# A change to a kernel

A Trainium2 kernel in raw Bass. Each change is traced through the code before it is run; then its result is given, and at the end why.

## The inputs

The reference program's inputs, by name, type and shape:

~~~text
L0_attn_x: float32 [8, 1024, 512]
L0_attn_Wq: float32 [512, 512]
L0_attn_bq: float32 [512]
L0_attn_Wk: float32 [512, 512]
L0_attn_bk: float32 [512]
L0_attn_Wv: float32 [512, 512]
L0_attn_bv: float32 [512]
L0_attn_Wo: float32 [512, 512]
L0_attn_bo: float32 [512]
L0_attn_Wq_lsr: float32 [16, 32, 32]
L0_attn_Wk_lsr: float32 [16, 32, 32]
L0_ffn_norm_weight: float32 [512]
L0_ffn_router_weight: float32 [16, 512]
L0_ffn_router_bias: float32 [16]
L0_ffn_fc1_weight: float32 [16, 2048, 512]
L0_ffn_fc1_bias: float32 [16, 2048]
L0_ffn_fc2_weight: float32 [16, 512, 2048]
L0_ffn_fc2_bias: float32 [16, 512]
~~~

## The kernel

This version passes the check below. Parts that the changes do not touch are left out, as marked.

~~~python
from contextlib import ExitStack
import numpy as np
import concourse.bass as bass
from concourse import mybir
F32 = mybir.dt.float32
F32R = mybir.dt.float32r
BF16 = mybir.dt.bfloat16
I32 = mybir.dt.int32
U32 = mybir.dt.uint32
ALU = mybir.AluOpType
ACT = mybir.ActivationFunctionType
AX = mybir.AxisListType
P = 128
D = 512
DC = D // P
HEADS = 16
DH = 32
HG = P // DH
GROUPS = HEADS // HG
T = 1024
TT = T // P
HALF = 512
# ... lines 23 to 28 stand in the diff
QT = HALF // P
Q_STRIPS = (HI, LO, HI)
K_STRIPS = (HI, HI, LO)
MAX_STRIP = 96
def raw(ap):
    return ap.bitcast(F32)
def plain(eng, semaphore, value, passed):
    eng.wait_ge(semaphore, value)
    eng.sem_inc(passed, 1)
def build_weights(nc, w, scratch, keep):
    with ExitStack() as ctx:
        sb = lambda name, shape, dt=F32: ctx.enter_context(nc.sbuf_tensor(name, shape, dt))
        sem = lambda name: ctx.enter_context(nc.semaphore(name))
        lq = sb("lq_blocks", [P, GROUPS, P])
        lk = sb("lk_blocks", [P, GROUPS, P])
        fold = sb("fold", [P, GROUPS, P])
        wq = sb("wq_rows", [P, GROUPS, D])
        wqf = sb("wq_folded", [P, GROUPS, DC, P])
        wk = sb("wk_cols", [P, DC, GROUPS, P])
        wv = sb("wv_cols", [P, DC, D])
        parts = sb("qk_parts", [P, GROUPS, 4, DC, P], F32R)
        bq = sb("bq_cols", [P, GROUPS])
        bv = sb("bv_cols", [P, GROUPS])
        bv_wide = sb("bv_wide", [P, GROUPS, P])
        bo = sb("bo_rows", [P, D])
        ones = sb("setup_ones", [P, P])
        ps_fold = ctx.enter_context(nc.psum_tensor("ps_fold", [P, GROUPS, P], F32))
        ps_wq = ctx.enter_context(nc.psum_tensor("ps_wq", [P, GROUPS, DC * P], F32))
        ps_bias = ctx.enter_context(nc.psum_tensor("ps_bias", [P, HALF], F32))
        ps_bo = ctx.enter_context(nc.psum_tensor("ps_bo", [P, D], F32))
        zeroed, blocks_in, in_q, in_rest = sem("zeroed"), sem("blocks_in"), sem("in_q"), sem("in_rest")
        fold_mm, folded, wq_mm, bias_done = sem("fold_mm"), sem("folded"), sem("wq_mm"), sem("bias_done")
        copied, split_hi, split_lo, stored = sem("copied"), sem("split_hi"), sem("split_lo"), sem("stored")
# ... lines 62 to 90 left out
        def _(pe):
            pe.wait_ge(blocks_in, 16 * 2 * HG)
            for g in range(GROUPS):
                mm = pe.matmul(ps_fold[:, g, :], lq[:, g, :], lk[:, g, :], start=True, stop=True)
            mm.then_inc(fold_mm, 1)
            pe.wait_ge(folded, 1)
            pe.wait_ge(in_q, 32)
            for g in range(GROUPS):
                for c in range(DC):
                    mm = pe.matmul(ps_wq[:, g, c * P:(c + 1) * P], wq[:, g, c * P:(c + 1) * P], fold[:, g, :],
                                   start=True, stop=True)
                mm.then_inc(wq_mm, 1)
            for g in range(GROUPS):
                mm = pe.matmul(ps_bias[:, g:g + 1], fold[:, g, :], bq[:, g:g + 1], start=True, stop=True)
            mm.then_inc(bias_done, 1)
            pe.wait_ge(wide, 2)
            pe.wait_ge(in_rest, 64)
            for c in range(DC):
                mm = pe.matmul(ps_bo[:], bv_wide[:, c, :], keep["wo"][:, c, :], start=(c == 0), stop=(c == DC - 1))
            mm.then_inc(bo_mm, 1)
        @block.vector
        def _(dve):
# ... lines 113 to 136 left out
            dve.tensor_tensor(keep["bo"][:], ps_bo[:], bo[:], ALU.add).then_inc(split_lo, 1)
# ... lines 138 to 141 left out
def attend_steps():
    return [(hh, j, max(0, j * P - hh * HALF)) for hh in range(2) for j in range(4 * hh + 4)]
def max_steps():
    out = []
    for h in range(HG):
        out += [(h, it, it, 0, (it + 1) * P) for it in range(4)]
        out += [(h, it, it, 0, HALF) for it in range(4, TT)]
        out += [(h, it + 4, it, HALF, (it + 1) * P - HALF) for it in range(4, TT)]
# ... lines 150 to 153 left out
RING = 3
# ... lines 155 to 207 left out
def plan_lead():
    g, m = GROUPS - AHEAD, len(max_steps())
    order = [("proj", g, i) for i in range(4)] + [("v", 0), ("v", 1)]
    fill = [("v", t) for t in range(2, TT)]
    for i in range(4):
        fill.insert(2 * i + 1, ("proj", g + 1, i))
    done = 0
    for n, item in enumerate(fill):
        order.append(item)
        share = m * (n + 1) // len(fill)
# ... lines 218 to 223 left out
        order += plan_slot(g)
    return order + plan_tail()
def build_attention(nc, w, x_dram, xT_dram, x1_dram, table, logits_dram, scratch, keep, NB):
    with ExitStack() as ctx:
        sb = lambda name, shape, dt=F32: ctx.enter_context(nc.sbuf_tensor(name, shape, dt))
        ps = lambda name, shape, dt=F32: ctx.enter_context(nc.psum_tensor(name, shape, dt))
        sem = lambda name: ctx.enter_context(nc.semaphore(name))
        xs = sb("x_parts", [P, 2, DC, T], F32R)
        wqk = sb("wqk_group", [P, 4, DC, P], F32R)
        nat = sb("natural", [P, 4, T])
        q_ops = sb("q_operands", [P, 2, HG, T], F32R)
        k_ops = sb("k_operands", [P, 2, HG, T], F32R)
        v = sb("v_rows", [P, TT, D])
        y = sb("y_cols", [P, GROUPS, T])
        probs = sb("probs", [P, PROB_BUFS, 2, HALF])
        mx = sb("max_slots", [P, HG, 12])
        mrow = sb("row_max", [P, HG, TT])
        mneg = sb("minus_max", [HG * TT, 2, P], F32R)
        den = sb("denominators", [P, HALF])
        xres = sb("x_residual", [P, 2, D])
        x1, xn = probs[:, 0], probs[:, 1]
        xnT = probs[:, 2:4].rearrange("p a b (c n) -> p (a b) c n", c=DC)
        stats = sb("ln_stats", [P, TT, 6])
        mv = sb("ln_mv", [P, 2, 2])
        std = sb("ln_std", [P, 2, 2])
        rstd = sb("ln_rstd", [P, 2, 2])
        rinv = sb("rms_inverse", [P, 2])
        eps = sb("eps_tile", [P, 2])
        warm = sb("exp_table", [P, 1])
        nw = sb("norm_weight", [P, D])
        rw = sb("router_weight", [P, DC, DH])
        rb = sb("router_bias", [P, 1])
# ... lines 256 to 263 stand in the diff
        db = ps("den_bank", [P, HALF])
        bank_full = [sem(f"bank{k}_full") for k in range(RING)]
        bank_free = [sem(f"bank{k}_free") for k in range(RING)]
        masked = sem("masked")
        consts, strip_zero, strips_filled, own_zeros, ident_ready = sem("consts"), sem("strip_zero"), sem("strips_filled"), sem("own_zeros"), sem("ident_ready")
        x_in, x_split, w_in = sem("x_in"), sem("x_split"), sem("w_in")
        x_hi = sem("x_hi")
        hi_ready, first_hi = sem("hi_ready"), sem("first_hi")
        sp_passed, pool_passed, dve_passed = sem("sp_passed"), sem("pool_passed"), sem("dve_passed")
        strips_sent = [sem(f"strips_sent{h}") for h in range(HG)]
        st_full, exp_done, pv_done, normed = sem("st_full"), sem("exp_done"), sem("pv_done"), sem("normed")
        y_drained, den_drained, rden_ready = sem("y_drained"), sem("den_drained"), sem("rden_ready")
        mx_joined, mneg_hi, m_sent = sem("mx_joined"), sem("mneg_hi"), sem("m_sent")
        res_in, x1_out = [sem(f"res_in{r}") for r in range(2)], [sem(f"x1_out{r}") for r in range(2)]
        bo_added, summed, stats_ready, mv_ready, std_ready, rstd_ready, x1_ready = (
            sem("bo_added"), sem("summed"), sem("stats_ready"), sem("mv_ready"), sem("std_ready"),
# ... lines 280 to 286 stand in the diff
        batch = plan_batch()
        lead_in = plan_lead()
        uses_bank = lambda item: item[0] not in ("scores", "values", "sums", "invert")
        diagonal = [j * P >= hh * HALF for hh, j, _ in steps]
        N_DIAG = 2 * sum(diagonal)
        def masked_through(k):
            return 2 * sum(diagonal[:k + 1])
        def slot_of(k, pair):
            return (2 * k + pair + 2) % PROB_BUFS
        assert PROB_BUFS == 4 and (2 * NE) % PROB_BUFS == 0
        def ends_half(item):
            return item[0] == "sums" and steps[item[2]][1] == 4 * steps[item[2]][0] + 3
        def turns(order):
            at, seen, n, used = {}, {}, 0, [0] * RING
            for item in order:
                if item == ("out", 0):
                    n += 1
                if uses_bank(item):
                    seen[item] = list(used)
                    at[item] = (n % RING, used[n % RING])
                    used[n % RING] += 1
                    n += 1
            return at, seen, used
        lead_turns, lead_seen, lead_used = turns(lead_in)
        batch_turns, batch_seen, batch_used = turns(batch)
        last = [i for i in batch if not (i[0] == "v" or i[0] == "proj" and i[1] >= GROUPS - AHEAD
                                         or i[0] in ("max", "maxT") and i[1] == GROUPS - 1)]
        last_turns, last_seen, _ = turns(last)
        def scope(b, lead=False):
            if lead:
                return lead_in, lead_turns, [0] * RING
            off = [lead_used[k] + b * batch_used[k] for k in range(RING)]
            if b == NB - 1:
# ... lines 320 to 325 left out
        def await_parts(eng, passed, b, g, lead=False):
            _, at, off = scope(b, lead)
            for i in (2, 3):
                bank, turn = at[("proj", g, i)]
                plain(eng, bank_free[bank], off[bank] + turn + 1, passed)
# ... lines 331 to 335 left out
        def _(sp):
# ... lines 337 to 343 left out
            def strips(b, slot, lead=False, heads=range(HG)):
                g = (slot + AHEAD) % GROUPS
                if 0 in heads:
                    await_parts(sp, sp_passed, b, slot, lead)
                    if not lead:
                        plain(sp, st_full, (b * GROUPS + slot + 1) * NE * HG, sp_passed)
                for h in heads:
                    src = slice(DH * h, DH * h + DH)
                    for s in range(3):
                        dst = slice(DH * s, DH * s + DH)
                        sp.dma_start(raw(q_ops[dst, g % 2, h, :]), nat[src, Q_STRIPS[s], :]).then_inc(strips_sent[h], 16)
                        sp.dma_start(raw(k_ops[dst, g % 2, h, :]), nat[src, 2 + K_STRIPS[s], :]).then_inc(strips_sent[h], 16)
            def run(b):
                more = not (b == NB - 1)
                for slot in range(GROUPS - AHEAD):
                    strips(b, slot)
                    if more or slot + 1 < GROUPS - AHEAD:
                        load_w((slot + AHEAD + 1) % GROUPS)
# ... lines 362 to 374 left out
            def store_logits(b, half):
                _, at, off = scope(b)
                bank, turn = at[("logit", half)]
                plain(sp, bank_free[bank], off[bank] + turn + 1, sp_passed)
                for q in range(QT):
                    sp.dma_start(logits_dram[:, bass.ds(b * T + half * HALF + q * P, P)],
                                 logits[q * DH:q * DH + E_N, half, :]).then_inc(logits_out[half], 16)
            def store(b, t):
                sp.wait_ge(x1_ready, b * TT + t + 1)
                sp.dma_start(x1_dram[bass.ds(b * T + t * P, P), :], x1[:, t % 2]).then_inc(x1_out[t % 2], 16)
                sp.wait_ge(xn_ready, b * TT + t + 1)
                sp.dma_start(table[bass.ds(b * T + t * P, P), 0:D], xn[:, t % 2]).then_inc(xn_out[t % 2], 16)
            load_x(0, 0)
            load_w(0)
            sp.wait_ge(router_zeroed, 2)
            sp.dma_start(nw[:], w["norm"].rearrange("(a n) -> a n", a=1).to_broadcast([P, D])).then_inc(router_in, 16)
            with nc.allow_non_contiguous_dma(reason="small router weights"):
                sp.dma_start(rw[:, :, 0:E_N], w["rwT"].rearrange("(c p) e -> p c e", p=P)).then_inc(router_in, 16)
                for q in range(QT):
                    sp.dma_start(rb[q * DH:q * DH + E_N, :], w["rb"].rearrange("(e a) -> e a", a=1)).then_inc(router_in, 16)
            await_parts(sp, sp_passed, 0, GROUPS - 2, True)
            load_w(1)
            strips(0, GROUPS - 2, True)
            strips(0, GROUPS - 1, True)
            load_w(2)
            each_batch(sp, run)
            for r in range(2):
                sp.wait_ge(x1_out[r], 16 * TT // 2 * NB)
                sp.wait_ge(xn_out[r], 16 * TT // 2 * NB)
                sp.wait_ge(logits_out[r], 16 * QT * NB)
        @block.gpsimd
        def _(pool):
            pool.memset(rw[:], 0.0).then_inc(router_zeroed, 1)
            pool.memset(rb[:], 0.0).then_inc(router_zeroed, 1)
            pool.memset(eps[:, 0:1], EPS)
            pool.memset(eps[:, 1:2], EPS * EPS).then_inc(consts, 1)
            pool.memset(ones[:], 1.0).then_inc(consts, 1)
            pool.memset(ident[:], 0.0).then_inc(own_zeros, 1)
            pool.memset(mask_q[:], 0.0).then_inc(own_zeros, 1)
            pool.wait_ge(own_zeros, 2)
# ... lines 415 to 423 stand in the diff
                    ins = pool.tensor_tensor(xs[:, LO, c, :], nat[:, c, :], raw(xs[:, HI, c, :]), ALU.subtract)
                ins.then_inc(x_split, 1)
            def mask_probs(b, g, k, pair):
                c0 = steps[k][2]
                s = (b * GROUPS + g) * NE + k
                block = probs[:, slot_of(k, pair), :, c0:c0 + P]
                plain(pool, exp_done, HG * s + 2 * pair + 2 + SCORE_BANKS, pool_passed)
                pool.affine_select(out=block, in_=block, compare_op=ALU.is_ge, fill=0.0, base=0,
                                   pattern=[[0, 2], [1, P]], channel_multiplier=-1).then_inc(masked, 1)
            def normalise(b, g, hh):
                n = 2 * (b * GROUPS + g) + hh
                half = y[:, g, hh * HALF:(hh + 1) * HALF]
                plain(pool, y_drained, n + 1, pool_passed)
                pool.wait_ge(rden_ready, DEN_PIECES * (n + 1))
                pool.tensor_tensor(half, half, den[:], ALU.mult).then_inc(normed, 1)
            def run(b):
                order, _, _ = scope(b)
                more = not (b == NB - 1)
                for item in order:
                    if item[0] == "invert" and item[3] == DEN_PIECES - 1:
                        normalise(b, item[1], item[2])
                    if item[0] == "scores" and diagonal[item[2]] and item[3] % 2 == 1:
                        mask_probs(b, item[1], item[2], item[3] // 2)
                    if more and item[0] == "values" and item[1] == GROUPS - AHEAD and item[2] == X_LO_AT:
                        split_x(b + 1)
                    if item[0] != "out":
                        continue
                    for t in (0, 1) if item[1] == 0 else (item[1],) if item[1] > 1 else ():
                        pool.wait_ge(res_in[t % 2], 16 * (b * (TT // 2) + t // 2 + 1))
                        pool.tensor_tensor(xres[:, t % 2], xres[:, t % 2], keep["bo"][:], ALU.add).then_inc(bo_added, 1)
            pool.memset(den[:], 0.0).then_inc(normed, 1)
            pool.wait_ge(normed, 1)
            pool.memset(raw(k_ops[MAX_STRIP:P]), 0.0).then_inc(strip_zero, 1)
            pool.wait_ge(strip_zero, 1)
            pool.memset(raw(k_ops[MAX_STRIP:MAX_STRIP + 2]), 1.0).then_inc(strips_filled, 1)
            pool.wait_ge(strips_filled, 1)
            pool.memset(raw(q_ops[MAX_STRIP:P]), 0.0).then_inc(strips_filled, 1)
# ... lines 461 to 463 left out
        def _(pe):
            def take(bank, turn, off):
                pe.wait_ge(bank_free[bank], off + turn)
            def run(b, lead=False):
                order, at, off = scope(b, lead)
                nxt = 0 if lead else b * GROUPS + 1
                for item in order:
# ... lines 471 to 478 left out
                        continue
                    if kind == "sums":
                        if steps[item[2]][1] == 0:
                            pe.wait_ge(den_drained, 2 * (b * GROUPS + item[1]) + steps[item[2]][0])
                        weigh(item[2], db, lambda h, j: ones[:]).then_inc(pv_done, 1)
                        continue
                    bank, turn = at[item]
                    out = shared[:, bank, :]
                    if kind == "maxT":
                        pe.wait_ge(mx_joined, 2 if lead else 2 * (nxt + item[1] + 1))
                    take(bank, turn, off[bank])
                    if kind == "v":
                        t = item[1]
                        if t == 0:
                            pe.wait_ge(x_split, 2 if lead else 2 * (b + 2))
                        mm = product(out, [(xs[:, a, c, t * P:(t + 1) * P], keep["wv"][:, w, c, :])
                                           for a, w in ((HI, HI), (LO, HI), (HI, LO)) for c in range(DC)])
                        mm.then_inc(bank_full[bank], 1)
                    elif kind == "proj":
                        g, i = item[1], item[2]
                        if i == 0:
                            pe.wait_ge(w_in, 16 * (g - (GROUPS - AHEAD) + 1 if lead else b * GROUPS + g + AHEAD + 1))
                            if lead:
                                pe.wait_ge(x_split, 2)
                            elif g == GROUPS - AHEAD:
                                pe.wait_ge(x_split, 2 * (b + 2))
                        which, hh = i // 2, i % 2
                        mm = product(out, [(wqk[:, 2 * which + w, c, :], xs[:, a, c, hh * HALF:(hh + 1) * HALF])
                                           for a, w in ((HI, HI), (LO, HI), (HI, LO)) for c in range(DC)])
                        mm.then_inc(bank_full[bank], 1)
                    elif kind == "max":
                        g, (h, _, it, k0, n) = item[1], maxes[item[2]]
# ... lines 511 to 522 stand in the diff
                    elif kind == "out":
                        t = item[1]
                        if t % (TT // 2) == 0:
                            pe.wait_ge(normed, 2 * GROUPS * (b + 1) + t // (TT // 2))
                        mm = product(out, [(y[:, c, t * P:(t + 1) * P], keep["wo"][:, c, :]) for c in range(DC)])
                        mm.then_inc(bank_full[bank], 1)
                    elif kind == "turn":
                        t = item[1]
                        pe.wait_ge(xn_ready, b * TT + t + 1)
                        for c in range(DC):
                            mm = pe.transpose(out[:, c * P:(c + 1) * P], xn[:, t % 2, c * P:(c + 1) * P], ident[:])
                        mm.then_inc(bank_full[bank], 1)
                    elif kind == "logit":
                        other, then = at[("turn", QT * item[1] + QT - 1)]
                        pe.wait_ge(bank_free[other], off[other] + then + 1)
                        for c in range(DC):
                            for q in range(QT):
                                mm = pe.matmul(out[q * DH:(q + 1) * DH, 0:P], rw[:, c, :], xnT[:, q, c, :],
                                               start=(c == 0), stop=(c == DC - 1), tile_position=(0, q * DH))
                        mm.then_inc(bank_full[bank], 1)
            def product(out, pairs):
                for n, (a, c) in enumerate(pairs):
                    mm = pe.matmul(out, a, c, start=(n == 0), stop=(n == len(pairs) - 1))
                return mm
            def scores(b, g, k, h):
                hh, j, c0 = steps[k]
                buf = g % 2
                s = HG * ((b * GROUPS + g) * NE + k) + h
                if k == 0 and h == 0:
                    pe.wait_ge(m_sent, 32 * (b * GROUPS + g + 1))
                pe.wait_ge(exp_done, s + 1)
                pe.matmul(st[:, (HG * k + h) % SCORE_BANKS, c0:HALF], k_ops[:, buf, h, j * P:(j + 1) * P],
                          q_ops[:, buf, h, hh * HALF + c0:(hh + 1) * HALF], start=True, stop=True).then_inc(st_full, 1)
# ... lines 556 to 564 left out
            def weigh(k, bank, rows):
                hh, j, c0 = steps[k]
                for h in range(HG):
                    mm = pe.matmul(bank[h * DH:(h + 1) * DH, c0:HALF], rows(h, j),
                                   probs[:, slot_of(k, h // 2), h % 2, c0:HALF],
                                   start=(j == 0), stop=(j == 4 * hh + 3), tile_position=(0, h * DH))
                return mm
            pe.wait_ge(consts, N_CONSTS)
# ... lines 573 to 576 left out
        def _(act):
            def run(b, lead=False):
                order, at, off = scope(b, lead)
                for item in order:
# ... lines 581 to 595 left out
                    src = shared[:, bank, :]
                    if kind == "v":
                        act.wait_ge(bank_full[bank], off[bank] + turn + 1)
                        act.activation(v[:, item[1], :], src, ACT.Copy).then_inc(bank_free[bank], 1)
                    elif kind == "proj":
                        g, i = item[1], item[2]
                        which, hh = i // 2, i % 2
                        act.wait_ge(bank_full[bank], off[bank] + turn + 1)
# ... lines 604 to 613 left out
                        act.activation(nat[:, 2 * which + HI, hh * HALF:(hh + 1) * HALF].bitcast(F32R), src,
                                       ACT.Identity, bias=bias[:, gn:gn + 1]).then_inc(hi_ready, 1)
                    elif kind == "maxT":
                        act.wait_ge(bank_full[bank], off[bank] + turn + 1)
# ... lines 618 to 622 left out
                        act.activation(mneg[:, HI, :], src[0:HG * TT, 0:P], ACT.Copy, scale=-1.0).then_inc(mneg_hi, 1)
                        act.wait_ge(bank_free[bank], off[bank] + turn + 1)
                        dst = q_ops[:, (item[1] + 1) % 2]
                        for part in (HI, LO):
                            act.dma_start(raw(dst[MAX_STRIP + part:MAX_STRIP + part + 1, :, :]).rearrange(
                                "a h (t p) -> a (h t) p", p=P), raw(mneg[:, part, :])).then_inc(m_sent, 16)
                    elif kind == "out":
# ... lines 630 to 632 left out
                        act.activation(std[:, r, 1:2], mv[:, r, 1:2], ACT.Sqrt, bias=eps[:, 1:2], scale=1.0 + EPS
# ... lines 634 to 638 left out
                    elif kind == "turn":
                        act.wait_ge(bank_full[bank], off[bank] + turn + 1)
                        act.activation(xnT[:, item[1] % QT], src.rearrange("p (c n) -> p c n", c=DC), ACT.Copy
                                       ).then_inc(bank_free[bank], 1)
                    elif kind == "logit":
                        act.wait_ge(logits_out[item[1]], 16 * QT * b)
                        act.wait_ge(bank_full[bank], off[bank] + turn + 1)
                        act.activation(logits[:, item[1], :], src[:, 0:P], ACT.Identity, bias=rb[:, 0:1]
                                       ).then_inc(bank_free[bank], 1)
# ... lines 648 to 651 left out
            def drain(b, g, hh, k):
                act.wait_ge(pv_done, (b * GROUPS + g) * NE + k + 2)
                act.activation(y[:, g, hh * HALF:(hh + 1) * HALF], yb[:], ACT.Copy).then_inc(y_drained, 1)
            def exps(b, g, k, h):
# ... lines 656 to 663 left out
                act.activation(probs[:, slot_of(k, h // 2), h % 2, c0:HALF], st[:, (HG * k + h) % SCORE_BANKS, c0:HALF],
                               ACT.Exp, scale=SCALE).then_inc(exp_done, 1)
# ... lines 666 to 669 left out
            act.wait_ge(consts, N_CONSTS)
# ... lines 671 to 675 left out
        def _(dve):
            def run(b, lead=False):
                order, at, off = scope(b, lead)
                for item in order:
                    kind = item[0]
                    if kind == "invert":
                        invert(b, *item[1:])
                        continue
                    if kind == "scores" and b < NB - 1 and item[1] == GROUPS - AHEAD and item[2:] == X_LO_DVE_AT:
                        for c in range(X_LO_POOL, DC):
                            dve.wait_ge(x_hi, DC * b + c + 1)
                            ins = dve.tensor_tensor(xs[:, LO, c, :], nat[:, c, :], raw(xs[:, HI, c, :]), ALU.subtract)
                        ins.then_inc(x_split, 1)
                    if ends_half(item):
                        n = 2 * (b * GROUPS + item[1]) + steps[item[2]][0]
                        dve.wait_ge(pv_done, (b * GROUPS + item[1]) * NE + item[2] + 2)
                        dve.wait_ge(normed, n + 1)
                        dve.tensor_copy(den[:], db[:]).then_inc(den_drained, 1)
                    if not uses_bank(item):
                        continue
                    bank, turn = at[item]
                    src = shared[:, bank, :]
                    if kind == "proj":
                        g, i = item[1], item[2]
                        which, hh = i // 2, i % 2
                        n = 4 * (g - (GROUPS - AHEAD) if lead else b * GROUPS + g + AHEAD) + i
                        dve.wait_ge(hi_ready, n + 1)
                        gn = (g + AHEAD) % GROUPS
                        bias = (keep["bq"], keep["bk"])[which]
                        cols = slice(hh * HALF, (hh + 1) * HALF)
                        dve.scalar_tensor_tensor(out=nat[:, 2 * which + LO, cols].bitcast(F32R), in0=src,
                                                 scalar=bias[:, gn:gn + 1], in1=nat[:, 2 * which + HI, cols],
                                                 op0=ALU.add, op1=ALU.subtract
                                                 ).then_inc(bank_free[bank], 1)
# ... lines 710 to 717 stand in the diff
                            dve.wait_ge(bank_free[k], off[k] + before)
                        dve.tensor_copy(mrow[:, :, 0:4], mx[:, :, 0:4]).then_inc(mx_joined, 1)
                        dve.tensor_tensor(mrow[:, :, 4:8], mx[:, :, 4:8], mx[:, :, 8:12], ALU.max
                                          ).then_inc(mx_joined, 1)
                        dve.wait_ge(mneg_hi, n + 1)
                        dve.scalar_tensor_tensor(out=mneg[:, LO, :], in0=src[0:HG * TT, 0:P], scalar=-1.0,
                                                 in1=raw(mneg[:, HI, :]), op0=ALU.mult, op1=ALU.subtract
                                                 ).then_inc(bank_free[bank], 1)
                    elif kind == "out":
                        layer_norm(b, item[1], bank, off[bank] + turn, src)
            def invert(b, g, hh, piece):
                n = 2 * (b * GROUPS + g) + hh
                width = HALF // DEN_PIECES
                cols = slice(piece * width, (piece + 1) * width)
                dve.wait_ge(den_drained, n + 1)
                dve.reciprocal(den[:, cols], den[:, cols]).then_inc(rden_ready, 1)
            def layer_norm(b, t, bank, turn, src):
                n = b * TT + t
                r = t % 2
                dve.wait_ge(bank_full[bank], turn + 1)
                dve.wait_ge(bo_added, n + 1)
                dve.wait_ge(x1_out[r], 16 * (b * (TT // 2) + t // 2))
                dve.tensor_tensor(x1[:, r], src, xres[:, r], ALU.add).then_inc(summed, 1)
                dve.wait_ge(summed, n + 1)
                dve.bn_stats(stats[:, t, :], x1[:, r]).then_inc(bank_free[bank], 1)
                plain(dve, bank_free[bank], turn + 1, dve_passed)
                dve.bn_aggr(mv[:, r, :], stats[:, t, :]).then_inc(mv_ready, 1)
                dve.wait_ge(std_ready, n + 1)
                dve.reciprocal(rstd[:, r], std[:, r]).then_inc(rstd_ready, 1)
                dve.wait_ge(rstd_ready, n + 1)
                dve.tensor_tensor(rinv[:, r:r + 1], std[:, r, 0:1], rstd[:, r, 1:2], ALU.mult).then_inc(rinv_ready, 1)
                dve.tensor_scalar(x1[:, r], x1[:, r], mv[:, r, 0:1], rstd[:, r, 0:1], ALU.subtract, ALU.mult
                                  ).then_inc(x1_ready, 1)
                if t >= 2:
                    _, at, off = scope(b)
                    other, then = at[("turn", t - 2)]
                    dve.wait_ge(bank_full[other], off[other] + then + 1)
                dve.wait_ge(xn_out[r], 16 * (b * (TT // 2) + t // 2))
                dve.wait_ge(rinv_ready, n + 1)
                dve.wait_ge(x1_ready, n + 1)
                dve.scalar_tensor_tensor(out=xn[:, r], in0=x1[:, r], scalar=rinv[:, r:r + 1], in1=nw[:],
                                         op0=ALU.mult, op1=ALU.mult).then_inc(xn_ready, 1)
            for c in range(DC):
                dve.wait_ge(first_hi, c + 1)
# ... lines 762 to 767 stand in the diff
F_N = 2048
FC = F_N // P
BLK = 4
NBLK = FC // BLK
def build_selection(nc, table, logits_dram, list_dram, NB):
    N = NB * T
    CAP = N // E_N
    ROWS = E_N * NB
    NCH = N // P
    LO_N = 32
    HI_N = max(CAP // LO_N, 1)
    with ExitStack() as ctx:
        sb = lambda name, shape, dt=F32: ctx.enter_context(nc.sbuf_tensor(name, shape, dt))
        ps = lambda name, shape, dt=F32: ctx.enter_context(nc.psum_tensor(name, shape, dt))
        sem = lambda name: ctx.enter_context(nc.semaphore(name))
        logits = sb("s_logits", [E_N, N])
        ident = sb("s_ident", [P, P])
        same = sb("s_same_expert", [ROWS, E_N, NB])
        before = sb("s_earlier_sequence", [ROWS, E_N, NB])
        lg = sb("s_logits_tokens", [P, NCH, E_N])
        red = sb("s_red", [P, NCH])
        x = sb("s_x", [ROWS, T])
        xs = sb("s_x_signed", [ROWS, T])
        junk = sb("s_junk", [ROWS, T])
        gt = sb("s_above", [ROWS, T])
        eq = sb("s_equal", [ROWS, T])
        ones = sb("s_ones", [ROWS, T])
        scan = sb("s_scan", [ROWS, T])
        sel = sb("s_selected", [ROWS, T])
        pos = sb("s_place", [ROWS, T])
        small = sb("s_small", [ROWS, 16])
        bits = sb("s_bits", [ROWS, 3], I32)
        counts = sb("s_counts", [ROWS, 3])
# ... lines 801 to 825 left out
        ps_join = ps("s_ps_join", [HI_N, HALF])
        ps_list = ps("s_ps_list", [2 * HI_N, 2, HALF])
        consts, made, x_in, lg_full = sem("s_consts"), sem("s_made"), sem("s_x_in"), sem("s_lg_full")
# ... lines 829 to 868 left out
        def _(pool):
            pool.memset(ident[:], 0.0).then_inc(made, 1)
            pool.memset(same[:], 1.0).then_inc(made, 1)
            pool.iota(iota_i[:], pattern=[[1, LO_N], [0, NCH]], base=0, channel_multiplier=0).then_inc(made, 1)
            pool.iota(cid_i[:], pattern=[[1, NCH]], base=0, channel_multiplier=0).then_inc(made, 1)
            pool.iota(pid_i[:], pattern=[[0, 1]], base=0, channel_multiplier=1).then_inc(made, 1)
            pool.wait_ge(made, 5)
            pool.affine_select(out=ident[:], in_=ident[:], compare_op=ALU.not_equal, fill=1.0, base=0,
                               pattern=[[-1, P]], channel_multiplier=1).then_inc(consts, 1)
            pool.affine_select(out=same[:], in_=same[:], compare_op=ALU.is_ge, fill=0.0, base=0,
                               pattern=[[-NB, E_N], [0, NB]], channel_multiplier=1).then_inc(made, 1)
            pool.wait_ge(made, 6)
            pool.affine_select(out=same[:], in_=same[:], compare_op=ALU.is_ge, fill=0.0, base=NB - 1,
                               pattern=[[NB, E_N], [0, NB]], channel_multiplier=-1).then_inc(made, 1)
            pool.wait_ge(made, 7)
            pool.affine_select(out=before[:], in_=same[:], compare_op=ALU.is_gt, fill=0.0, base=0,
                               pattern=[[NB, E_N], [1, NB]], channel_multiplier=-1).then_inc(consts, 1)
            pool.memset(join[:], 0.0).then_inc(join_zero, 1)
            pool.wait_ge(join_zero, 1)
            pool.affine_select(out=join[:], in_=join[:], compare_op=ALU.not_equal, fill=1.0, base=0,
                               pattern=[[-1, HI_N]], channel_multiplier=1).then_inc(join_zero, 1)
            pool.wait_ge(join_zero, 2)
            pool.affine_select(out=join[:], in_=join[:], compare_op=ALU.not_equal, fill=float(P), base=-HI_N,
                               pattern=[[-1, HI_N]], channel_multiplier=1).then_inc(consts, 1)
        @block.scalar
        def _(act):
# ... lines 895 to 901 left out
            def run(it, last):
                for r in range(2):
                    act.wait_ge(rows_ready, 2 * it + r + 1)
                    await_twin(act, list_mm, it, r)
                    act.activation(oh_tok[:, r, 0], oh_row[:, r], ACT.Copy, scale=pid[:, 0:1]
# ... lines 907 to 912 left out
        def _(pe):
            pe.wait_ge(consts, 2)
            pe.wait_ge(logits_in, 16)
            for c in range(NCH):
                mm = pe.transpose(ps_lg[:, c, :], logits[:, c * P:(c + 1) * P], ident[0:E_N, 0:E_N])
            mm.then_inc(lg_full, 1)
# ... lines 919 to 931 left out
            pe.wait_ge(consts, 3)
            pe.wait_ge(pos_ready, 1)
            for b in range(TT):
                mm = pe.transpose(ps_pos[:, b, :], pos[:, b * P:(b + 1) * P], ident[0:ROWS, 0:ROWS])
            mm.then_inc(pos_turned, 1)
# ... lines 937 to 941 left out
            def run(it, last):
                for r in range(2):
# ... lines 944 to 947 left out
                    for n in range(NCH):
                        mm = pe.matmul(ps_list[:, r, 0:LO_N], oh_tok[:, r, :, :, n].rearrange("p a h -> p (a h)"),
                                       oh_col[:, r, :, n], start=(n == 0), stop=(n == NCH - 1))
                    mm.then_inc(list_mm, 1)
# ... lines 952 to 956 left out
        def _(dve):
# ... lines 958 to 963 left out
            then(dve.tensor_reduce(red[:], ps_lg[:], AX.X, ALU.max))
# ... lines 965 to 967 left out
            then(dve.tensor_scalar(junk[:], x[:], 0.0, None, ALU.is_ge, ALU.add, accum_out=small[:, 0:1]))
# ... lines 969 to 972 left out
            then(dve.tensor_scalar(small[:, 1:2], ps_cnt[:, 0:1], float(CAP), None, ALU.is_ge))
            then(dve.tensor_scalar(small[:, 2:3], small[:, 1:2], 2.0, -1.0, ALU.mult, ALU.add))
            then(dve.tensor_scalar(small[:, 3:4], small[:, 1:2], float(2 * CAP - N - 1), float(N - CAP + 1),
                                   ALU.mult, ALU.add))
# ... lines 977 to 979 left out
            def search(i, done):
                dve.tensor_tensor(cand[:], thr[:].to_broadcast([ROWS, 3]), bits[:], ALU.bitwise_or).then_inc(d, 1)
                dve.wait_ge(d, done + 1)
                for j, mark in enumerate((junk, gt, eq)):
                    ins = dve.tensor_scalar(mark[:], xs[:], cand[:, j:j + 1].bitcast(F32), None, ALU.is_ge, ALU.add,
                                            accum_out=counts[:, j:j + 1])
# ... lines 986 to 989 left out
                dve.tensor_tensor(keep[:], ps_cnt[:, 5:8], small[:, 3:4].to_broadcast([ROWS, 3]), ALU.is_ge
# ... lines 991 to 1005 left out
            then(dve.tensor_scalar(gt[:], x[:], small[:, 7:8], None, ALU.is_gt, ALU.add, accum_out=small[:, 5:6]))
            then(dve.tensor_scalar(eq[:], x[:], small[:, 7:8], None, ALU.is_equal))
            dve.tensor_tensor_scan(scan[:], ones[:], eq[:], 0.0, ALU.mult, ALU.add).then_inc(tallied, 1)
            dve.wait_ge(offset, 1)
            then(dve.tensor_scalar(small[:, 8:9], ps_cnt[:, 2:3], -1.0, float(CAP), ALU.mult, ALU.add))
# ... lines 1011 to 1013 left out
            then(dve.tensor_tensor(sel[:], sel[:], gt[:], ALU.add))
            dve.tensor_tensor_scan(scan[:], ones[:], sel[:], 0.0, ALU.mult, ALU.add).then_inc(tallied, 1)
            dve.wait_ge(offset, 2)
            then(dve.tensor_copy(small[:, 10:11], ps_cnt[:, 4:5]))
            dve.scalar_tensor_tensor(out=pos[:], in0=scan[:], scalar=small[:, 10:11], in1=sel[:],
                                     op0=ALU.add, op1=ALU.mult).then_inc(pos_ready, 1)
# ... lines 1020 to 1022 left out
            then(dve.tensor_scalar(place[:].rearrange("p e s b -> p b (e s)"), ps_pos[:], -1.0, None, ALU.add))
# ... lines 1024 to 1030 left out
            then(dve.scalar_tensor_tensor(out=gated[:], in0=places.rearrange("p e c -> p c e"), scalar=0.0, in1=lg[:],
                                          op0=ALU.is_ge, op1=ALU.mult))
            then(dve.tensor_reduce(gsum[:, 0, :], gated[:], AX.X, ALU.add))
            then(dve.scalar_tensor_tensor(out=gsum[:, 1, :], in0=gsum[:, 0, :], scalar=0.0, in1=gsum[:, 0, :],
                                          op0=ALU.is_le, op1=ALU.add))
# ... lines 1036 to 1063 left out
def build_experts(nc, w, table, list_dram, x1_dram, out_dram, NB):
# ... lines 1065 to 1067 left out
    UNITS = N // HALF
    PAIRS = UNITS // 2
    with ExitStack() as ctx:
        sb = lambda name, shape, dt=F32: ctx.enter_context(nc.sbuf_tensor(name, shape, dt))
        ps = lambda name, shape, dt=F32: ctx.enter_context(nc.psum_tensor(name, shape, dt))
        sem = lambda name: ctx.enter_context(nc.semaphore(name))
# ... lines 1074 to 1086 left out
        ident = sb("m_ident", [P, P])
# ... lines 1088 to 1094 left out
        ps_t = ps("m_ps_t", [P, 2, HALF])
        ps_h = ps("m_ps_h", [P, 2, HALF])
        ps_y = ps("m_ps_y", [P, CT, HALF])
# ... lines 1098 to 1106 left out
        y_copied, out_ready, scattered, consts, zeroed = (sem("y_copied"), sem("out_ready"), sem("scattered"),
# ... lines 1108 to 1122 left out
        tokens = lambda dram, u: dram[u * HALF:(u + 1) * HALF, :].rearrange("(p t) d -> p t d", p=P)
# ... lines 1124 to 1199 left out
        def _(pool):
            pool.memset(eps[:], EPS).then_inc(eps_ready, 1)
            pool.memset(ident[:], 0.0).then_inc(zeroed, 1)
            pool.wait_ge(zeroed, 1)
            pool.affine_select(out=ident[:], in_=ident[:], compare_op=ALU.not_equal, fill=1.0, base=0,
                               pattern=[[-1, P]], channel_multiplier=1).then_inc(consts, 1)
# ... lines 1206 to 1211 left out
            def run(it, last):
                for r in range(2):
# ... lines 1214 to 1222 left out
                    for j in range(CT):
                        plain(pool, out_ready, CT * e + j + 1, passed)
                        pool.indirect_dma_start(out=x1_dram[:, :], out_offset=bass.IndirectOffsetOnAxis(
                            ap=idx[:, r, j:j + 1], axis=0), in_=out[:, j, :], in_offset=None,
                            compute_op=ALU.add).then_inc(scattered, 16)
            def finish_all():
# ... lines 1229 to 1232 left out
                for u in range(UNITS):
                    plain(pool, shift_ready, u // 2 + 1, passed)
                    for t in range(QT // 2, QT):
                        ins = pool.tensor_scalar(unit(u)[:, t, :], unit(u)[:, t, :], rstd[:, u, t:t + 1],
                                                 shift[:, u, t:t + 1], ALU.mult, ALU.add)
# ... lines 1238 to 1248 left out
        def _(act):
# ... lines 1250 to 1258 left out
            act.wait_ge(consts, 1)
            act.activation(gates[:, 0, :], ident[:, 0:CT], ACT.Copy).then_inc(gelu_done, 2)
# ... lines 1261 to 1298 left out
            def finish_pair(pair):
                act.wait_ge(shift_ready, pair + 1)
                for u in (2 * pair, 2 * pair + 1):
                    for t in range(QT // 2):
                        ins = act.activation(unit(u)[:, t, :], unit(u)[:, t, :], ACT.Identity,
                                             scale=rstd[:, u, t:t + 1], bias=shift[:, u, t:t + 1])
# ... lines 1305 to 1316 left out
            for j in range(CT):
                act.activation(out[:, j, :], out[:, j, :], ACT.Identity, scale=rstd[:, UNITS, j:j + 1],
                               bias=shift[:, UNITS, j:j + 1]).then_inc(out_ready, 1)
        @block.vector
        def _(dve):
# ... lines 1322 to 1346 left out
            def run(it, last):
                for r in range(2):
                    e = 2 * it + r
                    for f in range(FC):
# ... lines 1351 to 1365 left out
                        if not has_next(last, r) and measured_at(f) is not None:
                            u = measured_at(f)
                            measure(u)
                            if u >= 2 and u % 2 == 0:
                                scale(u // 2 - 1)
# ... lines 1371 to 1376 left out
                    for j in range(CT):
                        dve.tensor_tensor(out[:, j, :], ps_y[:, j, :], b2[:, r, :], ALU.add).then_inc(y_copied, 1)
# ... lines 1379 to 1391 left out
            def scale(pair, n=2):
# ... lines 1393 to 1398 left out
            def last_rows(e, r):
                scaled = (MEASURED - 1) // 2
                for u in range(MEASURED, UNITS):
                    measure(u)
                    if u % 2 == 0 and u // 2 - 1 >= scaled:
                        scale(u // 2 - 1)
# ... lines 1405 to 1407 left out
                for j in range(CT):
                    dve.tensor_tensor(out[:, j, :], ps_y[:, j, :], b2[:, r, :], ALU.add).then_inc(y_copied, 1)
                    if j == 1:
                        scale(PAIRS - 1)
                dve.wait_ge(rows_in, 16 * CT)
                for j in range(CT):
                    dve.wait_ge(y_copied, CT * e + j + 1)
                    dve.scalar_tensor_tensor(out=out[:, j, :], in0=out[:, j, :], scalar=gates[:, r, j:j + 1],
                                             in1=rows[:, j, :], op0=ALU.mult, op1=ALU.add).then_inc(mixed, 1)
# ... lines 1417 to 1424 left out
                scale(PAIRS, 1)
            each_pair(dve, run)
        @block.tensor
        def _(pe):
            def turn(r, c, cc):
                pe.wait_ge(xe_lo, cc)
                for j in range(CT):
                    mm = pe.transpose(ps_t[:, c % 2, j * P:(j + 1) * P], xg[:, r, j, c * P:(c + 1) * P], ident[:])
                mm.then_inc(t_full, 1)
            def product(bank, pairs, first, final):
                for n, (a, b) in enumerate(pairs):
                    mm = pe.matmul(bank, a, b, start=(first and n == 0), stop=(final and n == len(pairs) - 1))
                return mm
# ... lines 1438 to 1450 left out
            def fc2(e, r, f):
# ... lines 1452 to 1458 left out
                for j in range(CT):
                    mm = product(ps_y[:, j, :],
                                 [(hs[:, f % 2, a, j * P:(j + 1) * P], w2s[:, q, b, f % BLK, :]) for a, b in THREE],
                                 f == 0, f == FC - 1)
                mm.then_inc(fc2_done, 1)
            pe.wait_ge(consts, 1)
            pe.wait_ge(gathered[0], 16 * CT)
            for c in range(DC):
                if c == 0:
                    pe.transpose(ps_t[:, 0, 0:P], ident[:], ident[:]).then_inc(fc2_done, 1)
# ... lines 1469 to 1491 left out
        sb = lambda name, shape, dt=F32: ctx.enter_context(nc.sbuf_tensor(name, shape, dt))
# ... lines 1493 to 1503 left out
    B, S, _ = attn("x").shape
# ... lines 1505 to 1522 left out
~~~

## The check

Each version is built for the chip and then run in the instruction-level simulator with its race detector on. The run must end, and the outputs must be finite and agree with the reference within bounds. A version can fail by a data race, a semaphore race, a deadlock, NaN or inf, wrong values, a read of memory that it has not written, or a refusal by the build. The simulator fills memory that was never written with NaN and refuses most reads of bytes that still belong to an earlier tile. The race detector takes semaphore waits and drains, with what follows from them, as order. Queue order serves between TensorE's matmuls and transposes, except in the row-tile case below; on another engine it does not order a compute instruction's write after an earlier compute instruction's read, whatever the distance. It also counts as data races, when nothing orders them, two engines on one PSUM bank and 32-partition quadrant, reads included; two matmuls from different row tiles of one tiling mode into one bank and quadrant; and two Pool instructions in which different Q7 cores both read or both write the same 16 partitions, the cores being counted from each operand's start partition. A wait on an engine's compute instruction covers its earlier compute instructions. Most reads of SBUF or PSUM bytes last written under another tensor's name are refused, padding included.

## Change 1, to the kernel above

~~~diff
--- before.py
+++ after.py
@@ -23,6 +23,7 @@
 EPS = 1e-5
 SCALE = 1.0 / float(np.sqrt(DH))
 MASKED = -(2.0 ** 120)
+LOWEST = -3.0e38
 HI, LO = 0, 1
 E_N = 16
 TABLE = D + E_N
@@ -256,8 +257,7 @@
         logits = sb("logits_half", [P, 2, P])
         ones = sb("ones_f32", [P, DH])
         ident = sb("ident_f32", [P, P])
-        identb = sb("ident_bf16", [P, P], BF16)
-        mask_q = sb("mask_q_rows", [P, P], BF16)
+        mask_q = sb("mask_q_rows", [P, HALF], BF16)
         shared = ps("shared_banks", [P, RING, HALF])
         st = ps("scores_t", [P, SCORE_BANKS, HALF])
         yb = ps("y_bank", [P, HALF])
@@ -280,7 +280,7 @@
             sem("rstd_ready"), sem("x1_ready"))
         rinv_ready, xn_ready, router_zeroed, router_in = sem("rinv_ready"), sem("xn_ready"), sem("router_zeroed"), sem("router_in")
         xn_out, logits_out = [sem(f"xn_out{r}") for r in range(2)], [sem(f"logits_out{r}") for r in range(2)]
-        N_CONSTS = 5
+        N_CONSTS = 4
         STRIPS = 16 * 2 * len(Q_STRIPS)
         steps, maxes = attend_steps(), max_steps()
         NE, NM = len(steps), len(maxes)
@@ -415,9 +415,8 @@
             pool.affine_select(out=ident[:], in_=ident[:], compare_op=ALU.not_equal, fill=1.0, base=0,
                                pattern=[[-1, P]], channel_multiplier=1).then_inc(ident_ready, 1)
             pool.wait_ge(ident_ready, 1)
-            pool.tensor_copy(identb[:], ident[:]).then_inc(consts, 2)
-            pool.affine_select(out=mask_q[:], in_=mask_q[:], compare_op=ALU.is_ge, fill=MASKED, base=0,
-                               pattern=[[-1, P]], channel_multiplier=1).then_inc(consts, 1)
+            pool.affine_select(out=mask_q[:, HALF - P:HALF], in_=mask_q[:, HALF - P:HALF], compare_op=ALU.is_ge,
+                               fill=MASKED, base=0, pattern=[[-1, P]], channel_multiplier=1).then_inc(consts, 2)
             def split_x(n):
                 for c in range(X_LO_POOL):
                     plain(pool, x_hi, DC * (n - 1) + c + 1, pool_passed)
@@ -511,12 +510,9 @@
                         if item[2] % 12 == 0:
                             pe.wait_ge(strips_sent[h], (1 if lead else nxt + g + 1) * STRIPS)
                         buf = (g + 1) % 2
-                        diag = k0 + n == (it + 1) * P
-                        mm = pe.matmul(out[:, 0:n], q_ops[0:MAX_STRIP, buf, h, it * P:(it + 1) * P],
-                                       k_ops[0:MAX_STRIP, buf, h, k0:k0 + n], start=True, stop=not diag)
-                        if diag:
-                            mm = pe.matmul(out[:, n - P:n], identb[:], mask_q[:], start=False, stop=True)
-                        mm.then_inc(bank_full[bank], 1)
+                        pe.matmul(out[:, 0:n], q_ops[0:MAX_STRIP, buf, h, it * P:(it + 1) * P],
+                                  k_ops[0:MAX_STRIP, buf, h, k0:k0 + n], start=True, stop=True
+                                  ).then_inc(bank_full[bank], 1)
                     elif kind == "maxT":
                         pe.transpose(out[0:HG * TT, 0:P], mrow[:].rearrange("p h t -> p (h t)"), ident[:]
                                      ).then_inc(bank_full[bank], 1)
@@ -710,8 +706,13 @@
                     elif kind == "max":
                         h, slot, it, k0, n = maxes[item[2]]
                         dve.wait_ge(bank_full[bank], off[bank] + turn + 1)
-                        dve.tensor_reduce(mx[:, h, slot:slot + 1], src[:, 0:n], AX.X, ALU.max
-                                          ).then_inc(bank_free[bank], 1)
+                        if k0 + n == (it + 1) * P:
+                            dve.tensor_tensor_reduce(out=src[:, 0:n], in0=src[:, 0:n], in1=mask_q[:, HALF - n:HALF],
+                                                     scale=1.0, scalar=LOWEST, op0=ALU.add, op1=ALU.max,
+                                                     accum_out=mx[:, h, slot:slot + 1]).then_inc(bank_free[bank], 1)
+                        else:
+                            dve.tensor_reduce(mx[:, h, slot:slot + 1], src[:, 0:n], AX.X, ALU.max
+                                              ).then_inc(bank_free[bank], 1)
                     elif kind == "maxT":
                         n = 0 if lead else b * GROUPS + item[1] + 1
                         for k, before in enumerate(seen_by(b, item, lead)):
@@ -762,6 +763,7 @@
                 ins = dve.tensor_tensor(xs[:, LO, c, :], nat[:, c, :], raw(xs[:, HI, c, :]), ALU.subtract)
             ins.then_inc(x_split, 2)
             dve.memset(mrow[:], 0.0).then_inc(pv_done, 1)
+            dve.wait_ge(consts, N_CONSTS)
             dve.wait_ge(router_in, 16 * (2 + QT))
             run(0, lead=True)
             each_batch(dve, run)
~~~

### Trace

1. The diff, hunk by hunk.
 - `LOWEST = -3.0e38` is a new constant.
 - `identb` goes, and `mask_q` widens from [P, P] to [P, HALF] BF16.
 - `N_CONSTS` goes from 5 to 4.
 - Pool: the copy to `identb` goes. The `affine_select` now covers `mask_q[:, 384:512]` and adds 2 to `consts`.
 - PE, kind "max": the second matmul (the mask) goes. One matmul with start and stop increments `bank_full`.
 - DVE, kind "max": diagonal tiles use `tensor_tensor_reduce`, written in place into `shared`, with its accumulator to `mx`. The others keep `tensor_reduce`.
 - DVE start: a wait on `consts` at `N_CONSTS` before `run(0, lead=True)`.

2. `consts` count. The printed increments are 1 after the second `eps` memset, 1 after `ones`, and 2 at the `affine_select`. The sum is 4, equal to the new `N_CONSTS`. The old sum was 1 + 1 + 2 + 1 = 5, equal to the old constant. A wait for 4 is met only when all three incrementing instructions are complete, so no subset can meet it. PE, ACT and DVE all wait on the full total.

3. Did the removed copy carry any order? PE uses `ident` after its `consts` wait. The removed copy stood behind `pool.wait_ge(ident_ready, 1)`. The new `affine_select` stands behind the same wait, and its increment is needed for 4. So `ident` is complete when PE passes. The printed uses of `identb` were the copy and the mask matmul, both gone. Lines 573 to 576 are left out and are not guessed at.

4. Who writes `mask_q`? `pool.memset(mask_q[:], 0.0)` covers all 512 columns, as it takes the whole tensor, and increments `own_zeros`. Pool waits for `own_zeros` at 2, which needs both memsets, before the select. Thus columns 0 to 383 are zero and 384 to 511 are selected. The select keeps 0 where p - i >= 0 and puts -2^120 where i > p. -2^120 is a power of two within the BF16 exponent range. DVE then waits for all of `consts`. The select completes after a wait that covers the memset, so both writes precede every DVE read.

5. Could the new DVE wait hang? Pool reaches the select through `own_zeros` and `ident_ready`, both raised by Pool itself. No printed Pool wait before the select depends on DVE. DVE has already issued its first `x_split` increment of 2 and the `mrow` memset. ACT and PE already waited on the same total. No cycle exists.

6. Which steps are diagonal? `max_steps` gives three kinds.
 - it = 0: k0 = 0, n = 128, and 128 == 128, so it is diagonal. The mask is `mask_q[:, 384:512]`.
 - it = 3: n = 512, diagonal. The mask is columns 0:512, and the triangle falls on keys 384 to 511.
 - it = 4, first part: k0 = 0, n = 512 against 640, not diagonal.
 - it = 4, second part: k0 = 512, n = 128, sum 640, diagonal.
 - it = 7, second part: n = 512, sum 1024, diagonal.
 In each diagonal case the last 128 columns of the mask meet the last 128 keys. Row p is query it*128 + p, and column i of the block is key it*128 + i, masked for i > p. That equals the old product with identity.

7. Values. The operation is in0 + in1, times scale 1.0, with a maximum along the row started from -3.0e38. Masked elements come near -1.33e36, above the start value and finite. Every row keeps at least its own key, with an ordinary score, so the maximum is that of the allowed keys. Is the start value wrong for a small score? It is below all of them. Adding zero leaves the others as they were.

8. Operand legality. in0 is PSUM F32, in1 is SBUF BF16, and the output is F32 in PSUM. The Trainium skill's PSUM page allows one PSUM tensor input to VectorE and requires 4-byte writes; both hold. `accum_out` is an SBUF [P, 1] F32 slice. Only one SBUF tensor input is present, so the case of two SBUF inputs in different quadrants does not arise. The in-place access uses the same address and same step for read and write, and the PSUM operand excludes the two-port modes. Shapes are all [128, n].

9. The PSUM write: who else touches the bank? DVE first waits `bank_full[bank]` at off + turn + 1, so the matmul is complete. PE's next use of that bank waits in `take` on `bank_free`, which the new instruction increments. Middle trip: RING = 3, so a bank taken at turn u is taken at u + 1 only after DVE's increment. If the bank's former user was a "v" read by ACT, then ACT's `bank_free` precedes PE's matmul, which precedes DVE's write. For "proj", ACT's read raises `hi_ready`, on which DVE waits before freeing the bank. Earlier reads therefore all lie before the new write.

10. Accumulation bits. The VectorE write leaves `has_written` alone, as the PSUM page states. The next printed users of a shared bank begin with start=True or a transpose, so the modified scores are overwritten. The group that used to stay open over two matmuls is now one closed matmul.

11. `mx` slots. Diagonal slots are it for it < 4 and it + 4 for it ≥ 4, thus 0 to 3 and 8 to 11. The "maxT" copy still waits `bank_free[k]` for all banks through `seen_by`. The accumulator output belongs to the instruction that increments `bank_free`, so `mx` is covered. The next group's write into `mx` follows "maxT" on DVE, whose join increments `mx_joined`; PE waits for it before the transpose and before issuing later maxima, whose `bank_full` DVE awaits.

12. Space. The printed attention tensors reach 184008 bytes with `ident`, and 185032 with the new 1024-byte `mask_q`. For `keep`, taking wo 8192, wv in two parts 16384, bo 2048, bq and bk 32 gives 211688. Usable is about 208 KiB. About 1300 bytes remain, and padding of nine small tensors to 32 bytes costs about 200. The net growth is 512 bytes. The `keep` allocation itself lies in left-out lines, so some doubt stays here.

13. Weighing. No printed line gives a race, hang or wrong value. The riskiest new access is the in-place DVE write into `shared[:, bank, 0:n]`, closed by the `bank_full` wait before it and PE's `take` after it. The next is the read of `mask_q`, closed by `dve.wait_ge(consts, N_CONSTS)`. Remaining doubt lies in the builder's acceptance of the new instruction and in the narrow space margin. The forecast is a pass.

Verdict before the run: it passes the check (chance of passing: 84 in 100).

### Result

The version passed the check. It also gave the right result on a Trainium2 chip.

## Why change 1 passed

A near version was refused by the build:

~~~text
AssertionError: ran out of SBUF while allocating tensor mask_q_rows (dt.float32[128, 512]); need 2048B, have 1984B (base=227360, top=229344)
  line 1522, in kernel: build_program(nc, w["x"], w["xT"], w, out, B)
  line 1498, in build_program: build_attention(nc, w, x, xT, x1_dram, table, logits_dram, scratch, keep, NB)
  line 260, in build_attention: mask_q = sb("mask_q_rows", [P, HALF])
  line 229, in <lambda>: sb = lambda name, shape, dt=F32: ctx.enter_context(nc.sbuf_tensor(name, shape, dt))
~~~

From that version to this one:

~~~diff
--- before.py
+++ after.py
@@ -258,5 +258,5 @@
         ones = sb("ones_f32", [P, DH])
         ident = sb("ident_f32", [P, P])
-        mask_q = sb("mask_q_rows", [P, HALF])
+        mask_q = sb("mask_q_rows", [P, HALF], BF16)
         shared = ps("shared_banks", [P, RING, HALF])
         st = ps("scores_t", [P, SCORE_BANKS, HALF])
~~~

The change could most easily have broken on SBUF space, because the mask must now span 512 columns: the longest diagonal step has n = 512 and reads `mask_q[:, HALF - n:HALF]`. The line that keeps it within the memory is `mask_q = sb("mask_q_rows", [P, HALF], BF16)`, at 512 × 2 = 1024 bytes per partition.

The near version differs only in that line, which falls back to the default F32 and needs 512 × 4 = 2048 bytes. The message reports base=227360 and top=229344, hence 1984 bytes, 64 too few. With BF16 the same place leaves 1984 − 1024 = 960 bytes. `mask_q` is the last SBUF tensor that the printed part allocates before the PSUM ones. The deciding rule, that a tensor must fit between base and top, comes from the message.

BF16 loses nothing here: the mask holds 0 and -2^120, both exact, and in1 may have a narrower dtype than the scores. The in-place output stays F32 in PSUM, as the PSUM page requires. DVE's wait on `bank_full` comes before that write, and the same instruction's `bank_free` increment holds back PE's next `take`. `LOWEST` at -3.0e38 lies below every masked score.

The trace in hindsight. Step 12 decided the real risk, though its `keep` sizes rested on left-out lines. Its "About 1300 bytes remain" is false: the message gives 1984 − 1024 = 960. Even less its own padding of about 200, the estimate stays near 1100, so it would wrongly have let the 2048-byte mask fit. Its sums 184008, 185032 and 211688 recount correctly from its listed sizes, and so does the growth of 512.

Steps 2, 6, 9 and 11 recount correctly: `consts` 4, diagonal slots 0 to 3 and 8 to 11, bank turns, and the reuse of `mx`. Step 11 also leans on `seen_by`, whose body is left out. The result settles the doubts of step 13 about the builder's acceptance of `tensor_tensor_reduce` and about the space; the chip run also gave the right result.

To carry over. When a constant mask is widened in a nearly full SBUF, count its bytes per partition with the dtype in its allocation, and check that a narrower dtype holds its values exactly. Treat a margin as uncertain where part of the allocation is not visible.
